# A change to a kernel

A Trainium2 kernel in raw Bass. Each change is traced through the code before it is run; then its result is given, and at the end why.

## The inputs

The reference program's inputs, by name, type and shape:

~~~text
L0_attn_hidden_states: float32 [2, 1024, 512]
L0_attn_Wq: float32 [384, 512]
L0_attn_Wk: float32 [384, 512]
L0_attn_Wv: float32 [384, 512]
L0_attn_Wo: float32 [512, 384]
L0_attn_Wb: float32 [6, 512]
L0_attn_Wa: float32 [6, 512]
L0_attn_Wg: float32 [384, 512]
L0_attn_conv_q: float32 [384, 4]
L0_attn_conv_k: float32 [384, 4]
L0_attn_conv_v: float32 [384, 4]
L0_attn_o_norm_w: float32 [64]
L0_attn_A_log: float32 [6]
L0_attn_dt_bias: float32 [6]
L0_ffn_gate_W_packed: int32 [4096, 256]
L0_ffn_gate_scales: float32 [4096, 16]
L0_ffn_up_W_packed: int32 [4096, 256]
L0_ffn_up_scales: float32 [4096, 16]
L0_ffn_down_W_packed: int32 [512, 2048]
L0_ffn_down_scales: float32 [512, 128]
L1_attn_wq_d: float32 [512, 64]
L1_attn_wkv_d: float32 [512, 64]
L1_attn_wq_u: float32 [64, 256]
L1_attn_wk_u: float32 [64, 256]
L1_attn_wv_u: float32 [64, 512]
L1_attn_wo: float32 [512, 512]
L1_ffn_w_gate: float32 [512, 2048]
L1_ffn_w_up: float32 [512, 2048]
L1_ffn_w_down: float32 [2048, 512]
~~~

## The kernel

This version passes the check below. Parts that the changes do not touch are left out, as marked.

~~~python
from contextlib import ExitStack
import numpy as np
import concourse.bass as bass
from concourse import mybir
F32 = mybir.dt.float32
F32R = mybir.dt.float32r
F16 = mybir.dt.float16
BF16 = mybir.dt.bfloat16
I32 = mybir.dt.int32
ALU = mybir.AluOpType
ACT = mybir.ActivationFunctionType
AX = mybir.AxisListType
P = 128
BATCH, SEQ, DIM = 2, 1024, 512
# ... lines 15 to 532 left out
def delta_rule(nc, stream, ident, mask, hidden, qkv, beta, decay, eye, w_out):
    with Scope(nc, "dr", give_back=True) as s:
# ... lines 535 to 624 left out
        def _(sp):
            sp.dma_start(w32, w_out.rearrange("(k p) n -> p k n", p=P)).then_inc(arrived, 16)
            def load(c):
                for b in range(BATCH):
                    cols = slice(b * SEQ + c * CHUNK, b * SEQ + (c + 1) * CHUNK)
                    sp.dma_start(raw[c % 2][:, b], qkv[:, :, cols].rearrange("i p t -> p i t")).then_inc(raw_in[c % 2], 16)
# ... lines 631 to 666 left out
            load(0)
            load(1)
# ... lines 669 to 672 left out
            load(2)
            take_blocks(1)
            give_blocks(0)
            for c in range(CHUNKS):
                if c + 3 < CHUNKS:
                    sp.wait_ge(qk_ps, FOURS * (c + 2))
                    load(c + 3)
# ... lines 680 to 1277 left out
QUAD = 4
QUADS = HEADS1 // QUAD
QTILES = SEQ // P
# ... lines 1281 to 1404 left out
                                      tables[:, x, :], ALU.mult).then_inc(part_done, 1)
                if n:
                    low(n - 1)
            passes(dve, body)
            low(BATCH * QUADS - 1)
        @block.gpsimd
        def _(pool):
            def body(n, b, quad):
                pool.wait_ge(part_done, 2 * n + 6)
                pool.wait_ge(stored[quad % 2], 32 * (QUADS // 2 * b + quad // 2) + 32)
                pool.tensor_tensor(rot[:, quad % 2, :], part[:, 2 * (n % 2), :], part[:, 2 * (n % 2) + 1, :], ALU.add).then_inc(rot_done, 1)
            passes(pool, body)
        @block.scalar
        def _(act):
            act.wait_ge(arrived, 32)
            act.copy(wu_hi[:], wu32[:]).then_inc(wu_hi_done, 1)
            def body(n, b, quad):
                act.wait_ge(rot_done, n + 1)
                act.copy(rot_hi[:, quad % 2, :], rot[:, quad % 2, :]).then_inc(rot_hi_done, 1)
            passes(act, body)
SPLIT = 768
PROBS = QTILES
OUT_ROWS = 2 * HEAD_DIM1 + 2
OUT_COLS = HEAD_DIM1 + 1
AHEAD = QTILES + 4
BEHIND = 3
def softmax_heads(nc, ident, values, rotated, mixed):
    with Scope(nc, "att") as s:
        q_stack = [s.sb(f"q_stack{j}", [P, SEQ], F32R) for j in range(QUAD)]
        k_stack = [s.sb(f"k_stack{j}", [P, SEQ], F32R) for j in range(QUAD)]
        top = [s.sb(f"top{b}", [P, STACK + QTILES]) for b in range(2)]
        top_rows = s.sb("top_rows", [P, P], F32R)
        split_values = s.sb("split_values", [P, 2, QTILES, P], F32R)
        whole_values = s.sb("whole_values", [P, 2, QTILES, P])
        probs = s.sb("probs", [P, PROBS, SEQ])
        p_hi, p_lo = s.sb("p_hi", [P, 4, SPLIT], F32R), s.sb("p_lo", [P, 4, SPLIT], F32R)
        out_t = s.sb("out_t", [P, SEQ])
        fold = s.sb("fold", [P, OUT_COLS])
        inverse = s.sb("inverse", [P, QTILES])
        q_scores, k_scores = s.ps("q_scores", [P, 2, TB]), s.ps("k_scores", [P, 2, TB])
        out_first, out_rest = s.ps("out_first", [P, TB]), s.ps("out_rest", [P, 2, TB])
        turned = s.ps("turned", [P, TB])
        loaded = [s.sem(f"loaded{j}") for j in range(QUAD)]
        ones_done = s.sem("ones_done")
        a_done, max_done, top_turned, top_copied, top_done = (
            s.sem(x) for x in ("a_done", "max_done", "top_turned", "top_copied", "top_done"))
        b_done, exp_done, hi_done, lo_done = (s.sem(x) for x in ("b_done", "exp_done", "hi_done", "lo_done"))
        v_hi_done, v_lo_done, v_whole_done = (s.sem(x) for x in ("v_hi_done", "v_lo_done", "v_whole_done"))
        out_done, copied_act, copied_dve = (s.sem(x) for x in ("out_done", "copied_act", "copied_dve"))
        out_turned, inverse_done, mixed_done = (s.sem(x) for x in ("out_turned", "inverse_done", "mixed_done"))
        block = s.block()
        PASSES = BATCH * QUADS
        HEADS = QUAD * PASSES
        TURN = 4
        T = QTILES
        TOP = slice(STACK, STACK + T)
        TOP_ROW = slice(STACK, STACK + 1)
        ZERO_ROW = slice(P - P // 4, P - P // 4 + 1)
        REST = TB // 2
        ONES_MADE = 11 + 3 * QUAD
        def values_of(n, j):
            return values[:, bass.ds(n, 1), :, j, :].rearrange("p o t d -> p (o t) d")
        def passes(engine, body):
            body(0, True, False)
            with engine.Fori(1, PASSES - 1) as n:
                body(n, False, False)
            body(PASSES - 1, False, True)
        @block.sync
        def _(sp):
            sp.wait_ge(ones_done, ONES_MADE)
            def load(n, j):
                for first, dst, which, copies in ((0, q_stack[j], 0, 0), (0, q_stack[j], 1, 0),
                                                  (LATENT, k_stack[j], 0, P * SEQ), (LATENT, k_stack[j], 1, P * SEQ)):
                    at = rotated[n, 0 if copies else which, first + HALF * j:first + HALF * (j + 1), :]
                    src = bass.AP(tensor=at.tensor, offset=at.offset, ap=[[copies, 2], [SEQ, HALF], [1, SEQ]])
                    rows = slice(which * STACK // 2, (which + 1) * STACK // 2)
                    sp.dma_start(dst[rows, :].bitcast(F32), src).then_inc(loaded[j], 16)
                sp.dma_start(q_stack[j][TOP_ROW, :].bitcast(F32), k_stack[j][ZERO_ROW, :].bitcast(F32))\
                  .then_inc(loaded[j], 16)
            def place_top(g):
# ... lines 1485 to 1493 stand in the diff
                if g + QUAD < HEADS:
                    sp.wait_ge(b_done, T * (g + 1))
                    load(g // QUAD + 1, g % QUAD)
        @block.gpsimd
        def _(pool):
            def low(at, slot, buffer):
                pool.wait_ge(hi_done, at + 1)
                pool.tensor_tensor(p_lo[:, buffer, :], probs[:, slot, 0:SPLIT],
                                   p_hi[:, buffer, :].bitcast(F32), ALU.subtract).then_inc(lo_done, 1)
            def low_values(g, n, j):
                pool.wait_ge(v_hi_done, g + 1)
# ... lines 1505 to 1510 stand in the diff
                for j in range(QUAD):
                    g = QUAD * n + j
                    for t in range(T):
                        low(T * g + t, t, t % 4)
                        if t == 5 and not (last and j == QUAD - 1):
                            low_values(g + 1, n + (j + 1) // QUAD, (j + 1) % QUAD)
            passes(pool, body)
        @block.scalar
        def _(act):
            act.preload_act_table(ACT.Exp)
            def high_values(g, n, j, first):
                if not first:
                    act.wait_ge(out_done, T * (g - 1))
                act.copy(split_values[:, j % 2, :, 0:HEAD_DIM1], values_of(n, j)).then_inc(v_hi_done, 1)
            def copy_out(g, first):
                act.wait_ge(out_done, T * (g + 1))
                if not first:
                    act.wait_ge(out_turned, g)
                act.copy(out_t[:, 0:TB], out_first[:]).then_inc(copied_act, 1)
            def high(at, slot, buffer, first):
                act.wait_ge(exp_done, at + 1)
                if not first:
                    act.wait_ge(out_done, at - 3)
                act.copy(p_hi[:, buffer, :], probs[:, slot, 0:SPLIT]).then_inc(hi_done, 1)
            def body(n, first, last):
                for j in range(QUAD):
                    g = QUAD * n + j
                    early = first and j == 0
                    for t in range(T):
                        at = T * g + t
                        act.wait_ge(b_done, at + 1)
                        if not (early and t < PROBS):
                            act.wait_ge(out_done, at - PROBS + 1)
                        act.activation(probs[:, t, :], k_scores[:], ACT.Exp).then_inc(exp_done, 1)
                        if t == BEHIND and not early:
                            copy_out(g - 1, first and j == 1)
                        if not (early and t == 0):
                            high(at - 1, (t - 1) % T, (t - 1) % 4, early and t < 5)
                        if t == BEHIND + 1 and not (last and j == QUAD - 1):
                            high_values(g + 1, n + (j + 1) // QUAD, (j + 1) % QUAD, early)
            act.wait_ge(ones_done, ONES_MADE)
            high_values(0, 0, 0, True)
            passes(act, body)
            high(T * HEADS - 1, T - 1, (T - 1) % 4, False)
            copy_out(HEADS - 1, False)
        @block.vector
        def _(dve):
            ones = probs[:, 0, :]
            dve.memset(ones, 1.0).then_inc(ones_done, 1)
# ... lines 1560 to 1568 stand in the diff
            for j in range(QUAD):
                dve.tensor_copy(k_stack[j][TOP_ROW, :], ones[TOP_ROW, :]).then_inc(ones_done, 1)
            for target in (split_values, whole_values):
                sums = target[:, :, :, 2 * HEAD_DIM1:OUT_ROWS].rearrange("p b t x -> p (b t) x")
                dve.tensor_copy(sums, ones[:, 0:4 * T].rearrange("p (t x) -> p t x", x=2)).then_inc(ones_done, 1)
            for half in range(2):
                rows = slice(half * HEAD_DIM1, (half + 1) * HEAD_DIM1)
                dve.tensor_copy(fold[rows, 0:HEAD_DIM1], ident[rows, rows]).then_inc(ones_done, 1)
            dve.tensor_copy(fold[TOP_ROW, HEAD_DIM1:OUT_COLS], ones[TOP_ROW, 0:1]).then_inc(ones_done, 1)
            def whole(g, n, j, first):
                if not first:
                    dve.wait_ge(out_done, T * (g - 1))
                dve.tensor_copy(whole_values[:, j % 2, :, 0:HEAD_DIM1], values_of(n, j)).then_inc(v_whole_done, 1)
            def maximum(g, buffer, t, first, scores=q_scores):
                if t == 0 and not first:
                    dve.wait_ge(top_turned, g - 1)
                dve.wait_ge(a_done, T * g + t + 1)
                dve.tensor_reduce(top[buffer][:, STACK + t:STACK + t + 1], scores[:], AX.XY, ALU.max,
                                  negate=True).then_inc(max_done, 1)
            def copy_top(g, first):
                dve.wait_ge(top_turned, g + 1)
                if not first:
                    dve.wait_ge(top_done, 16 * g)
                dve.tensor_copy(top_rows[TOP, :], turned[TOP, 0:P]).then_inc(top_copied, 1)
            def copy_out(g, first):
                dve.wait_ge(out_done, T * (g + 1))
                if not first:
                    dve.wait_ge(out_turned, g)
                dve.tensor_copy(out_t[:, TB:].rearrange("p (a q) -> p a q", a=2), out_rest[:, :, 0:REST])\
                   .then_inc(copied_dve, 1)
            by_query = turned[:, 0:T * OUT_COLS].rearrange("p (t d) -> p t d", d=OUT_COLS)
            def normalise_head(g, n, j):
                dve.wait_ge(out_turned, g + 1)
                dve.reciprocal(inverse[:], by_query[:, :, HEAD_DIM1]).then_inc(inverse_done, 1)
                dve.wait_ge(inverse_done, g + 1)
                dst = mixed[:, bass.ds(n, 1), :, HEAD_DIM1 * j:HEAD_DIM1 * (j + 1)].rearrange("p o t d -> p (o t) d")
                dve.tensor_tensor(dst, by_query[:, :, 0:HEAD_DIM1],
                                  inverse[:].unsqueeze(2).broadcast_to([P, T, HEAD_DIM1]), ALU.mult).then_inc(mixed_done, 1)
            def body(n, first, last):
                for j in range(QUAD):
                    g = QUAD * n + j
                    early = first and j == 0
                    for t in range(T):
                        ahead, tile = divmod(t + AHEAD, T)
                        if t == BEHIND and not early:
                            copy_out(g - 1, first and j == 1)
                        if not (last and j + ahead >= QUAD):
                            maximum(g + ahead, (j + ahead) % 2, tile, first and j + ahead < 2)
                        if t == TURN and not (last and j == QUAD - 1):
                            copy_top(g + 1, False)
                        if t == BEHIND + 2 and not (last and j == QUAD - 1):
                            whole(g + 1, n + (j + 1) // QUAD, (j + 1) % QUAD, early)
                        if t == T - 2 and not early:
                            normalise_head(g - 1, n - (j == 0), (j - 1) % QUAD)
            whole(0, 0, 0, True)
            for t in range(T):
                maximum(0, 0, t, True, (q_scores, k_scores)[t % 2])
            copy_top(0, True)
            for t in range(AHEAD - T):
                maximum(1, 1, t, True, (q_scores, k_scores)[t % 2])
            passes(dve, body)
            copy_out(HEADS - 1, False)
            normalise_head(HEADS - 1, PASSES - 1, QUAD - 1)
        @block.tensor
        def _(pe):
            pe.wait_ge(ones_done, ONES_MADE)
            def query_scores(g, n, j, t, prologue=False):
                if t == 0:
                    pe.wait_ge(loaded[j], 80 * (n + 1))
                scores = k_scores if prologue and t % 2 else q_scores
                if not prologue:
                    pe.wait_ge(max_done, T * g + t)
                elif T * g + t >= 2:
                    pe.wait_ge(max_done, T * g + t - 1)
                for half in range(2):
                    last = pe.matmul(scores[:, half, :], q_stack[j][:, t * P:(t + 1) * P],
                                     k_stack[j][:, half * TB:(half + 1) * TB], start=True, stop=True)
                last.then_inc(a_done, 1)
            def turn_top(g, buffer, first):
                pe.wait_ge(max_done, T * (g + 1))
# ... lines 1649 to 1651 left out
            def key_scores(g, j, t, first):
# ... lines 1653 to 1656 left out
                for half in range(2):
                    last = pe.matmul(k_scores[:, half, :], k_stack[j][:, t * P:(t + 1) * P],
                                     q_stack[j][:, half * TB:(half + 1) * TB], start=True, stop=True)
                last.then_inc(b_done, 1)
            def output(g, buffer, t, first):
# ... lines 1662 to 1669 left out
                for part, done in ((p_hi, None), (p_lo, lo_done)):
# ... lines 1671 to 1673 left out
                    pe.matmul(out_first[:], split_values[:, buffer, t, :], part[:, t % 4, 0:TB], start=start, stop=stop)
                    pe.matmul(out_rest[:, 0, 0:REST], split_values[:, buffer, t, :], part[:, t % 4, TB:], start=start, stop=stop)
                pe.matmul(out_rest[:, 1, 0:REST], whole_values[:, buffer, t, :], probs[:, t, SPLIT:],
# ... lines 1677 to 1825 left out
def sparse_feed_forward(nc, stream, feat_hi, feat_lo, weights, staged, arrived, out):
    with Scope(nc, "sp") as s:
# ... lines 1828 to 1848 left out
        def _(sp):
            def load(group, part):
                load_sparse(sp, staged, arrived, weights, group, part)
            for g in range(SPARSE_GROUPS - 1):
                sp.wait_ge(w_lo_done, 3 * g + 1)
                load(g, 2)
                sp.wait_ge(w_lo_done, 3 * g + 2)
                load(g + 1, 1)
                sp.wait_ge(w_lo_done, 3 * g + 3)
                load(g + 1, 0)
            sp.wait_ge(w_lo_done, 3 * (SPARSE_GROUPS - 1) + 1)
            load(SPARSE_GROUPS - 1, 2)
# ... lines 1861 to 2063 left out
        at = slice(side * LATENT, (side + 1) * LATENT)
# ... lines 2065 to 2097 left out
~~~

## The check

Each version is built for the chip and then run in the instruction-level simulator with its race detector on. The run must end, and the outputs must be finite and agree with the reference within bounds. A version can fail by a data race, a semaphore race, a deadlock, NaN or inf, wrong values, a read of memory that it has not written, or a refusal by the build. The simulator fills memory that was never written with NaN and refuses most reads of bytes that still belong to an earlier tile. The race detector takes semaphore waits and drains, with what follows from them, as order. Queue order serves between TensorE's matmuls and transposes, except in the row-tile case below; on another engine it does not order a compute instruction's write after an earlier compute instruction's read, whatever the distance. It also counts as data races, when nothing orders them, two engines on one PSUM bank and 32-partition quadrant, reads included; two matmuls from different row tiles of one tiling mode into one bank and quadrant; and two Pool instructions in which different Q7 cores both read or both write the same 16 partitions, the cores being counted from each operand's start partition. A wait on an engine's compute instruction covers its earlier compute instructions. Most reads of SBUF or PSUM bytes last written under another tensor's name are refused, padding included.

## Change 1, to the kernel above

~~~diff
--- before.py
+++ after.py
@@ -1485,9 +1485,11 @@
                 sp.wait_ge(top_copied, g + 1)
                 row = q_stack[g % QUAD][TOP_ROW, :].rearrange("r (t q) -> r t q", t=T)
                 sp.dma_start(row.bitcast(F32), top_rows[TOP, :].bitcast(F32)).then_inc(top_done, 16)
-            for j in range(QUAD):
+            for j in range(QUAD // 2):
                 load(0, j)
             place_top(0)
+            for j in range(QUAD // 2, QUAD):
+                load(0, j)
             for g in range(HEADS):
                 if g + 1 < HEADS:
                     place_top(g + 1)
@@ -1505,6 +1507,11 @@
                 pool.tensor_tensor(split_values[:, j % 2, :, HEAD_DIM1:2 * HEAD_DIM1], values_of(n, j),
                                    split_values[:, j % 2, :, 0:HEAD_DIM1].bitcast(F32),
                                    ALU.subtract).then_inc(v_lo_done, 1)
+            pool.memset(split_values[:].bitcast(F32), 0.0).then_inc(ones_done, 1)
+            pool.memset(whole_values[:], 0.0).then_inc(ones_done, 1)
+            for j in range(QUAD // 2, QUAD):
+                pool.memset(q_stack[j][P // 2:, :].bitcast(F32), 0.0).then_inc(ones_done, 1)
+                pool.memset(k_stack[j][P // 2:, :].bitcast(F32), 0.0).then_inc(ones_done, 1)
             pool.wait_ge(ones_done, ONES_MADE)
             low_values(0, 0, 0)
             def body(n, first, last):
@@ -1560,9 +1567,7 @@
             for b in range(2):
                 dve.memset(top[b][:], 0.0).then_inc(ones_done, 1)
             dve.memset(fold[:], 0.0).then_inc(ones_done, 1)
-            dve.memset(split_values[:].bitcast(F32), 0.0).then_inc(ones_done, 1)
-            dve.memset(whole_values[:], 0.0).then_inc(ones_done, 1)
-            for j in range(QUAD):
+            for j in range(QUAD // 2):
                 dve.memset(q_stack[j][P // 2:, :].bitcast(F32), 0.0).then_inc(ones_done, 1)
                 dve.memset(k_stack[j][P // 2:, :].bitcast(F32), 0.0).then_inc(ones_done, 1)
             dve.wait_ge(ones_done, 6 + 2 * QUAD)
~~~

### Trace

1. The hunks in order.
- Hunk 1, SP: the prologue loads split. `load(0, 0)` and `load(0, 1)` come before `place_top(0)`, `load(0, 2)` and `load(0, 3)` after it. Touches `q_stack[2..3]`, `k_stack[2..3]`, `loaded[2..3]`, `top_copied`, `top_done`.
- Hunk 2, Pool: six new memsets before `pool.wait_ge(ones_done, ONES_MADE)`: all of `split_values`, all of `whole_values`, partitions 64 to 127 of `q_stack[2..3]` and `k_stack[2..3]`. Each adds 1 to `ones_done`.
- Hunk 3, DVE: the same six memsets are removed; the stack loop runs over j = 0, 1. `dve.wait_ge(ones_done, 6 + 2 * QUAD)` is unchanged.

2. Constants. QUAD = 4, T = QTILES = 1024 / 128 = 8, AHEAD = 12, TURN = 4. `ONES_MADE = 11 + 3 * QUAD` = 23. The mid wait is 6 + 8 = 14.

3. Count of `ones_done` before the change, all from DVE. First group: `ones` 1, `top` 2, `fold` 1, the two value tiles 2, stacks 8, total 14, which matches the mid wait. Second group: `k_stack[j][TOP_ROW, :]` copies 4, `sums` copies 2, `fold` halves 2, `fold[TOP_ROW, ...]` 1, total 9. 14 + 9 = 23 = ONES_MADE.

4. Count after the change. DVE before its wait: 1 + 2 + 1 + 4 = 8. Pool before its wait: 2 + 4 = 6. Sum 14. DVE after its wait: 9, total 23. Neither Pool's memsets nor DVE's first eight instructions wait on anything in this block, so 14 is reached, then 23. No deadlock arises from the counts.

5. Can different increments meet a wait? Only two values are waited for in the printed lines. The wait for 14 is DVE's, and the nine later increments sit behind that wait, so the increments that can precede it are exactly the 8 + 6 memsets. The value 14 needs all of them on every schedule. The waits for 23 (SP, Pool, ACT, PE) need the grand total. Intermediate values are reached in varying order, but no printed line waits for them. Both waits are unambiguous.

6. Pool memset against DVE's later writes. `dve.tensor_copy(sums, ...)` writes columns `2 * HEAD_DIM1:OUT_ROWS` of both value tiles, and `dve.tensor_copy(k_stack[j][TOP_ROW, :], ...)` writes a row of `k_stack[2..3]`. Both follow `dve.wait_ge(ones_done, 6 + 2 * QUAD)`, which by step 5 includes Pool's six. The write-after-write is ordered by that line.

7. Other users of the value tiles.
- `whole(0, 0, 0, True)` on DVE writes `whole_values[:, 0, :, 0:HEAD_DIM1]` after the wait for 14.
- `high_values(0, 0, 0, True)` follows `act.wait_ge(ones_done, ONES_MADE)`.
- `low_values(0, 0, 0)` writes `split_values` on Pool after `pool.wait_ge(ones_done, ONES_MADE)`, a semaphore wait that covers Pool's own memsets.
- PE begins with `pe.wait_ge(ones_done, ONES_MADE)`.
- SP's loads and its read of `k_stack[j][ZERO_ROW, :]` (partition 96, inside the zeroed half) follow `sp.wait_ge(ones_done, ONES_MADE)`.
Every first read finds bytes written under the same tensor name as before.

8. Legality. All six destinations come from `s.sb`, so Pool touches no PSUM. The float32r tiles are written through `.bitcast(F32)`; Pool already writes `p_lo` and `split_values`. Start partitions are 0 and 64, both quadrant boundaries. A memset is among the operations that the Trainium skill lists for Pool in "GPSIMD Engine Reference". No allocation changes.

9. Neighbours on Pool. The six memsets run back to back with no wait, and the same skill page warns that consecutive Pool instructions are no barrier between Q7 cores. The check counts two Pool instructions in which different cores both write the same 16 partitions, cores counted from each operand's start partition. By hand:
- `split_values[:]`, `whole_values[:]`: start 0, partitions 64 to 79 belong to core 4, 80 to 95 to core 5, 96 to 111 to core 6, 112 to 127 to core 7.
- `q_stack[2][P // 2:, :]`: start 64, so partitions 64 to 79 belong to core 0, 80 to 95 to core 1, 96 to 111 to core 2, 112 to 127 to core 3.
So `pool.memset(whole_values[:], 0.0)` and the next instruction, `pool.memset(q_stack[2][P // 2:, :]...)`, write partitions 64 to 79 through cores 4 and 0.

10. Is there order between those two? The lines between them hold no `wait_ge` and no drain; the first Pool wait is `pool.wait_ge(ones_done, ONES_MADE)`, after all six. The tensors differ, so no byte is shared, but the rule is worded on the same 16 partitions and not on bytes, and same-byte pairs would already fall under the ordinary race rule. The four stack memsets among themselves all start at 64 and agree on cores; the two value memsets both start at 0 and agree. The mixed pairs (two value memsets times four stack memsets) are unordered on every schedule and meet the rule as stated. This is a data race.

11. Pool after the wait. `low_values` and `low` start at partition 0 and write partitions 64 to 127 with cores 4 to 7, but the wait for 23 orders them after the start-64 memsets.

12. Hunk 1, deadlock. `place_top(0)` waits `top_copied >= 1`. That needs `copy_top(0, True)`, so `top_turned >= 1`, so `max_done >= 8`, so `a_done` 1 to 8 from `query_scores` of head 0, which waits `loaded[0] >= 80` (five DMAs of 16). Head 0 uses j = 0; the prologue's four extra tiles (AHEAD - T = 4) are head 1, j = 1. Both are loaded before `place_top(0)`. PE's issue order is left out; on DVE, head 2 first appears at g = 0, t = 4, `divmod(16, 8)` = (2, 0), after `copy_top(0, True)`. The printed lines show no cycle.

13. Hunk 1, data. `place_top(0)` writes `q_stack[0][TOP_ROW, :]`; the moved loads write stacks 2 and 3, each on its own `loaded[j]`. `load(0, 2)` zeroes `q_stack[2][TOP_ROW, :]`, and `place_top(2)` overwrites it after `top_copied >= 3`, which follows head 2's scores and hence `loaded[2] >= 80`. `load(0, 3)` is issued before `place_top(1)` blocks, so head 3 is not starved. The last trip, g = HEADS - 1, is untouched. The removed DVE memsets carried no waits.

14. Weighing. The counts of 14 and 23 hold, the cross-engine writes close on those waits, and the reordered loads show no cycle. One fault stands: the unordered Pool memsets with start partitions 0 and 64, present on every schedule at the start of `softmax_heads`. The residual doubt is whether the core rule applies across different tensors. The forecast is a data race between `pool.memset(whole_values[:], 0.0)` (or the `split_values` one) and the first `q_stack[2][P // 2:, :]` memset.

Verdict before the run: it fails with a data race (chance of passing: 22 in 100).

### Result

The version failed with a data race.

~~~text
RaceCondition: Serialization hazard (Pool instruction with Q7 core 4 writing SBUF partitions 64-79 then Pool instruction with Q7 core 0 writing SBUF partitions 64-79): the earlier instruction is Pool instruction #521 and engine Pool is only synchronized with Pool instructions through #519 when the current instruction issues; two Q7 cores both reading, or both writing, the same 16 SBUF partitions at the same time can corrupt data and hang the Pool engine (seen on trn2 hardware). Make the Pool engine wait for the earlier instruction's completion before it issues the current one.
Earlier instruction:
I-10662 :  PL Memset out=[dt.float32@att_whole_values_set:[[2048, 128], [1, 2048]]] mode=Const constant=0  update:S[att_ones_done]++1
Current instruction:
I-10663 :  PL Memset out=[dt.float32@att_q_stack2_set+65536:[[1024, 64], [1, 1024]]] mode=Const constant=0  update:S[att_ones_done]++1
~~~

## Trying a fix

Steps 9 and 10 found it: #521 (I-10662) is the `whole_values` memset with core 4 on partitions 64-79, I-10663 the `q_stack[2]` memset with core 0. Pool must wait once between the two start-partition groups; count 10 needs both value memsets and DVE's eight.

~~~diff
--- before.py
+++ after.py
@@ -1510,4 +1510,5 @@
             pool.memset(split_values[:].bitcast(F32), 0.0).then_inc(ones_done, 1)
             pool.memset(whole_values[:], 0.0).then_inc(ones_done, 1)
+            pool.wait_ge(ones_done, 2 + 2 * QUAD)
             for j in range(QUAD // 2, QUAD):
                 pool.memset(q_stack[j][P // 2:, :].bitcast(F32), 0.0).then_inc(ones_done, 1)
~~~

DVE adds 8 and stops at its wait for 14, so 10 needs Pool's two value memsets as well; this orders every mixed pair. Pool's four later increments follow the new wait, and DVE's last nine need them, so nothing uncounted races and no cycle appears. Totals 14 and 23 stay. No space is added. The remaining risk is a second fault hidden behind this one, perhaps in the reordered loads against left-out TensorE lines. Chance of passing: 90 in 100.

The patched version passed the check.

The run confirms that the wait for 10 closes the fault in the simulator; the patched version was not run on a chip. It cures the fault but adds more order than needed: Pool's four stack memsets now also wait for DVE's first eight and lose that overlap. A semaphore of Pool's own for the two value memsets would keep it.

## Why change 1 failed

The deciding rule comes from the check and its message: two Q7 cores must not both write the same 16 partitions at once, whatever the tensor. Before the change these memsets ran on DVE, where the rule does not apply.

The message reports corruption and Pool hangs seen on trn2. The Trainium skill's "GPSIMD Engine Reference" confirms that consecutive Pool instructions are no barrier between cores. This kernel was not run on a chip.

The trace in hindsight. Steps 9 and 10 decided it, and they hold. The counts 8 + 6 = 14 and 14 + 9 = 23 recount correctly. The result settles the doubt in step 14: the core rule applies across different tensors. Step 12 rested on left-out PE lines, as it said, and step 13 on the left-out value of `STACK`; the patched version keeps the reordered loads and the same totals, so the check finds no fault there.

To carry over. When work moves to Pool, compare the start partitions and the ranges of Pool instructions that both read or both write the same 16 partitions with no order, by a semaphore wait or a drain, between them. Where an operand that starts at 64 and one that starts at 0 overlap in partitions, different Q7 cores serve the same 16 partitions, even in different tensors. Memset operands that share no partitions do not meet the rule.
